# A change to a kernel

A Trainium2 kernel in raw Bass. Each change is traced through the code before it is run; then its result is given, and at the end why.

## The inputs

From the reference program:

~~~python
kernel_name = 'mk_conv_seq_d1_conv_nhwc128_r2_e515cf'
_drawn_inputs = setup_inputs
def setup_inputs(seed: int=0):
    np.random.seed(seed)
    _w = jnp.asarray
    def _rec_inputs():
        import jax
        import jax.numpy as jnp
        _gk = jax.random.key(seed)
        x = -0.0002928 + 1 * jax.random.normal(jax.random.fold_in(_gk, 1), (8, 32, 32, 64), jnp.float32)
        return x
    x = _rec_inputs()
    def _L0_conv_setup():
        import jax, jax.numpy as jnp
        import numpy as np
        GROUPS = 8
        EPS = 1e-05
        def group_norm(x, gamma, beta):
            B, H, W, C = x.shape
            g = GROUPS
            xg = x.reshape(B, H, W, g, C // g)
            mean = jnp.mean(xg, axis=(1, 2, 4), keepdims=True)
            var = jnp.var(xg, axis=(1, 2, 4), keepdims=True)
            xg = (xg - mean) / jnp.sqrt(var + EPS)
            return gamma * xg.reshape(B, H, W, C) + beta
        key = jax.random.key(seed)
        ks = jax.random.split(key, 6)
        B, H, W, C = (8, 32, 32, 64)
        s = 1.0 / np.sqrt(C)
        return {'x': jax.random.normal(ks[0], (B, H, W, C), jnp.float32), 'gamma': jnp.ones((C,), jnp.float32), 'beta': jnp.zeros((C,), jnp.float32), 'wq': jax.random.normal(ks[1], (C, C), jnp.float32) * s, 'bq': jnp.zeros((C,), jnp.float32), 'wk': jax.random.normal(ks[2], (C, C), jnp.float32) * s, 'bk': jnp.zeros((C,), jnp.float32), 'wv': jax.random.normal(ks[3], (C, C), jnp.float32) * s, 'bv': jnp.zeros((C,), jnp.float32), 'wp': jax.random.normal(ks[4], (C, C), jnp.float32) * s, 'bp': jnp.zeros((C,), jnp.float32)}
    _L0_conv_all = _L0_conv_setup()
    _L0_conv_in = {k: v for k, v in _L0_conv_all.items() if k in ('gamma', 'beta', 'wq', 'bq', 'wk', 'bk', 'wv', 'bv', 'wp', 'bp')}
    del _L0_conv_all
    return {'x': x, 'L0_conv_gamma': _L0_conv_in['gamma'], 'L0_conv_beta': _L0_conv_in['beta'], 'L0_conv_wq': _L0_conv_in['wq'], 'L0_conv_bq': _L0_conv_in['bq'], 'L0_conv_wk': _L0_conv_in['wk'], 'L0_conv_bk': _L0_conv_in['bk'], 'L0_conv_wv': _L0_conv_in['wv'], 'L0_conv_bv': _L0_conv_in['bv'], 'L0_conv_wp': _L0_conv_in['wp'], 'L0_conv_bp': _L0_conv_in['bp']}
def setup_inputs(seed=0):
    import zlib
    import numpy as np
    out = dict(_drawn_inputs(seed))
    spreads = {'L0_conv_gamma': (1.0, 0.2),
     'L0_conv_beta': (0.0, 0.1),
     'L0_conv_bq': (0.0, 0.562),
     'L0_conv_bk': (0.0, 0.8),
     'L0_conv_bv': (0.0, 0.1),
     'L0_conv_bp': (0.0, 0.1)}
    factors = {}
    for name, (base, spread) in spreads.items():
        noise = np.random.default_rng([zlib.crc32(name.encode()), seed]).standard_normal(out[name].shape)
        drawn = base * np.exp(spread * noise) if base else spread * noise
        out[name] = jnp.asarray(drawn.astype(out[name].dtype))
    for name, factor in factors.items():
        out[name] = (out[name] * factor).astype(out[name].dtype)
    return out
~~~

## The kernel

This version passes the check below. Parts that the changes do not touch are left out, as marked.

~~~python
import numpy as np
import concourse.bass as bass
from concourse import mybir
from contextlib import ExitStack
def attention_block(nc, x, bp, beta, packed_in, x_turned, out):
    fp32 = mybir.dt.float32
    fp32r = mybir.dt.float32r
    ALU = mybir.AluOpType
    ACT = mybir.ActivationFunctionType
    AX = mybir.AxisListType
    BATCH, HEIGHT, WIDTH, C = x.shape
    PIXELS = HEIGHT * WIDTH
    P = 128
    T = PIXELS // P
    HALF = PIXELS // 2
    PAIRS = T // 2
    DEN_TILES = 4
    ROWS = P // DEN_TILES
    SCALE = float(C) ** -0.5
    EPS = 1e-5
    RING = 3
    SUMS = T - 1
    DMA = 16
    COLUMNS = 5
    CONSTS = 2 * P + COLUMNS
    x_nat = x.rearrange("b h w c -> b (h w) c").rearrange("b (p t) c -> b p (t c)", p=P)
    out_nat = out.rearrange("b h w c -> b (h w) c").rearrange("b (p t) c -> b p (t c)", p=P)
    def in_all_partitions(v):
        return v.rearrange("(o c) -> o c", o=1).to_broadcast([P, C])
    ctx = ExitStack()
    with ctx:
        def sb(name, shape, dt=fp32):
            return ctx.enter_context(nc.sbuf_tensor(name, shape, dt))
        def ps(name, shape):
            return ctx.enter_context(nc.psum_tensor(name, shape, fp32))
        def sem(name):
            return ctx.enter_context(nc.semaphore(name))
# ... lines 38 to 61 left out
        residual = [sb(f"residual{z}", [P, T * C]) for z in range(BATCH)]
# ... lines 63 to 69 left out
        inv_den = sb("inv_den", [P, BATCH, T])
# ... lines 71 to 88 left out
        y_out = [sb(f"y_out{u}", [P, T * C]) for u in range(2)]
        scores = [ps(f"scores{u}", [P, PIXELS]) for u in range(2)]
# ... lines 91 to 98 left out
        max_placed = [sem(f"max_placed{u}") for u in range(2)]
        y_stored = [sem(f"y_stored{u}") for u in range(2)]
# ... lines 101 to 103 left out
        guard_done = sem("guard_done")
# ... lines 105 to 139 left out
        q_first_lo_done = sem("q_first_lo_done")
        q_lo_done = sem("q_lo_done")
        k_first_hi_done = sem("k_first_hi_done")
        k_hi_done = sem("k_hi_done")
        keys_done = sem("keys_done")
        first_step_done = sem("first_step_done")
        step_done = sem("step_done")
        first_lo_done = sem("first_lo_done")
        step_hi_done = sem("step_hi_done")
        step_lo_done = sem("step_lo_done")
        chunk_made = sem("chunk_made")
        max_done = sem("max_done")
        maxT_made = sem("maxT_made")
        maxT_copied = sem("maxT_copied")
        scores_made = sem("scores_made")
        exp_done = sem("exp_done")
        pv_done = sem("pv_done")
        attn_copied = sem("attn_copied")
        sum_done = sem("sum_done")
        last_sum_done = sem("last_sum_done")
        den_made = sem("den_made")
        den_copied = sem("den_copied")
        den_turned = sem("den_turned")
        inv_done = sem("inv_done")
        w_vp_s_done = sem("w_vp_s_done")
        y_made = sem("y_made")
        y_mul_done = sem("y_mul_done")
        y_done = sem("y_done")
        def pixels(ap):
            return ap.rearrange("p (t c) -> p t c", t=T)
        def per_channel(ap):
            return ap.unsqueeze(1).to_broadcast([P, T, C])
        def exists(b):
            return b < BATCH
        def flip_of(b, i):
            return (i + 1) % 2 if b == 0 else i % 2
        MEAN_ROW = slice(2 * P, 2 * P + C)
        GAIN_ROW = slice(2 * P + C, 3 * P)
        FIRST_GAIN_ROW = slice(3 * P, 3 * P + C)
        BIAS_ROW = slice(3 * P + C, 4 * P)
        LAST = BATCH - 1
        block = ctx.enter_context(nc.Block())
        @block.sync
        def _(sp):
            def load_turned(z):
                sp.dma_start(x_T[z][:, :], x_turned[z]).then_inc(xT_loaded[z], DMA)
            def load_x(z):
                sp.dma_start(values[z][:, :], x_nat[z]).then_inc(x_loaded[z], DMA)
            def place_max(p):
                sp.wait_ge(maxT_copied, p)
                if p <= 2:
                    sp.wait_ge(rows_cleared, 2)
                else:
                    sp.wait_ge(scores_made, T * (p - 1))
                for row in (0, C):
                    sp.dma_start(max_rows[p % 2][row:row + 1, :].bitcast(fp32).rearrange("o (t q) -> o t q", t=T),
                                 max_T[p % 2][:, :].bitcast(fp32)).then_inc(max_placed[p % 2], DMA)
            def store(b):
                sp.wait_ge(y_done, b + 1)
                sp.dma_start(out_nat[b], y_out[b % 2][:, :]).then_inc(y_stored[b % 2], DMA)
            load_turned(0)
            sp.dma_start(packed[:, 0:CONSTS], packed_in[:, 0:CONSTS]).then_inc(consts_loaded, DMA)
            load_turned(1)
            sp.dma_start(packed[:, CONSTS:], packed_in[:, CONSTS:]).then_inc(weights_loaded, DMA)
            for of, to in ((bp, bp_all), (beta, beta_all)):
                sp.dma_start(to[:, :], in_all_partitions(of)).then_inc(rows_loaded, DMA)
            load_x(0)
            load_turned(2)
            load_x(1)
            for z in range(3, BATCH):
                load_turned(z)
                load_x(z - 1)
            load_x(LAST)
            for b in range(LAST):
                place_max(b + 1)
                if b > 0:
                    store(b - 1)
            store(LAST - 1)
            for h in range(2):
                half = slice(h * HALF // 2, (h + 1) * HALF // 2)
                sp.wait_ge(y_done, LAST + PAIRS * (h + 1))
                sp.dma_start(out_nat[LAST][:, half], y_out[LAST % 2][:, half]).then_inc(last_stored, DMA)
            sp.wait_ge(y_stored[0], DMA * (BATCH // 2))
            sp.wait_ge(y_stored[1], DMA * (BATCH // 2 - 1))
            sp.wait_ge(last_stored, 2 * DMA)
        @block.gpsimd
        def _(pool):
            def rstd_of(z):
                pool.wait_ge(var_eps_done, z + 1)
                nc.gpsimd.tensor_tensor(rstd[:, z:z + 1], var_eps[:, z:z + 1], minus_half[:, :],
                                        ALU.pow).then_inc(rstd_done, 1)
            def first_steps(s):
                pool.wait_ge(keys_done, s + 1)
                nc.gpsimd.tensor_tensor(step[s][:, :], keys[s][:, P:HALF], keys[s][:, 0:HALF - P],
                                        ALU.subtract).then_inc(first_step_done, 1)
            def split_first(s):
                if s == 0:
                    pool.wait_ge(k_first_hi_done, 1)
                    pool.wait_ge(keys_done, 1)
                else:
                    pool.wait_ge(k_hi_done, s)
                if s >= RING:
                    pool.wait_ge(scores_made, T * (s - RING + 1))
                nc.gpsimd.tensor_tensor(first_lo[s % RING][:, :], keys[s % 2][:, 0:P],
                                        k_hi[s % RING][:, 0:P].bitcast(fp32), ALU.subtract).then_inc(first_lo_done, 1)
            def split_step(s):
                pool.wait_ge(step_hi_done, s + 1)
                nc.gpsimd.tensor_tensor(step_lo[s % RING][:, :], step[s % 2][:, :],
                                        step_hi[s % RING][:, :].bitcast(fp32), ALU.subtract).then_inc(step_lo_done, 1)
            def sum_probs(b, i):
                if i == 1:
                    pool.wait_ge(exp_done, T * b + 2)
                    if b >= 2:
                        pool.wait_ge(den_made, b - 1)
                    so_far = probs[0]
                else:
                    pool.wait_ge(exp_done, T * b + i + 1)
                    pool.wait_ge(sum_done, SUMS * b + i - 1)
                    so_far = prob_sum[b % 2]
                nc.gpsimd.tensor_tensor(prob_sum[b % 2][:, :], so_far[:, :], probs[i][:, :],
                                        ALU.add).then_inc(sum_done, 1)
            nc.gpsimd.memset(minus_half[:, :], -0.5).then_inc(half_done, 1)
            pool.wait_ge(half_done, 1)
            nc.gpsimd.memset(max_rows[0][:, :].bitcast(fp32), 0.0).then_inc(rows_cleared, 1)
            nc.gpsimd.memset(max_rows[1][:, :].bitcast(fp32), 0.0).then_inc(rows_cleared, 1)
            rstd_of(0)
            pool.wait_ge(rows_loaded, 2 * DMA)
            nc.gpsimd.tensor_tensor(beta_bp[:, :], beta_all[:, :], bp_all[:, :], ALU.add).then_inc(beta_bp_done, 1)
            rstd_of(1)
            first_steps(0)
# ... lines 270 to 291 left out
        def _(act):
            def sum_turned(z):
                act.wait_ge(xT_loaded[z], DMA)
                if z > 1:
                    act.wait_ge(sum_T_done, z - 1)
                nc.scalar.activation(unused[0][:, :], x_T[z][:, :], ACT.Copy,
                                     accum_out=sum_T[:, z:z + 1]).then_inc(sum_T_done, 1)
            def copy_mean(z):
                act.wait_ge(mean_made, z + 1)
                if z == 3:
                    act.wait_ge(var_eps_done, z)
                if z > 3:
                    act.wait_ge(den_made, z - 3)
                nc.scalar.copy(minus_mean[:, z:z + 1], misc[:, 2 * P:2 * P + 1]).then_inc(mean_done, 1)
            def sum_squares(z):
                if z < 2:
                    act.wait_ge(first_mean_done, z + 1)
                else:
                    act.wait_ge(mean_done, z - 1)
                if z > 0:
                    act.wait_ge(squares_done, z)
                nc.scalar.activation(unused[1][:, :], x_T[z][:, :], ACT.Square, bias=minus_mean[:, z:z + 1],
                                     accum_out=square_sum[:, z:z + 1]).then_inc(squares_done, 1)
            def gain_of(s):
                act.wait_ge(rstd_done, s + 1)
                nc.scalar.activation(gain_col[:, s:s + 1], rstd[:, s:s + 1], ACT.Identity,
                                     scale=gamma_col).then_inc(gain_done, 1)
            def round_q(s, x_half, made_in):
                half = slice(x_half * HALF, (x_half + 1) * HALF)
                if x_half == 0:
                    act.wait_ge(q_made, s + 1)
                nc.scalar.activation(q_hi[s % RING][:, half], made_in, ACT.Identity,
                                     bias=bias_q[:, 0:1]).then_inc(q_hi_done, 1)
            def copy_keys(s, made_in):
                act.wait_ge(k_made, s + 1)
                if s == 0:
                    act.wait_ge(k_first_hi_done, 1)
                if s >= 2:
                    act.wait_ge(first_lo_done, s - 1)
                nc.scalar.activation(keys[s % 2][:, :], made_in, ACT.Identity,
                                     bias=bias_k[:, 0:1]).then_inc(keys_done, 1)
            def round_k(s):
                act.wait_ge(keys_done, s + 1)
                nc.scalar.copy(k_hi[s % RING][:, :], keys[s % 2][:, :]).then_inc(k_hi_done, 1)
            def round_step(s):
                if s < 2:
                    act.wait_ge(first_step_done, s + 1)
                else:
                    act.wait_ge(step_done, s - 1)
                nc.scalar.copy(step_hi[s % RING][:, :], step[s % 2][:, :]).then_inc(step_hi_done, 1)
            def exp_tile(b, i):
                act.wait_ge(scores_made, T * b + i + 1)
                if b > 0:
                    act.wait_ge(pv_done, T * (b - 1) + i + 1)
                    act.wait_ge(sum_done, SUMS * (b - 1) + max(i, 1))
                nc.scalar.activation(probs[i][:, :], scores[flip_of(b, i)][:, :], ACT.Exp,
                                     scale=SCALE).then_inc(exp_done, 1)
            def copy_attn(b):
                act.wait_ge(pv_done, T * b + T)
                if b >= 2:
                    act.wait_ge(y_made, b - 1)
                nc.scalar.copy(attn_T[b % 2][:, :], attn[:, :]).then_inc(attn_copied, 1)
            def copy_den(b, made_in):
                act.wait_ge(den_made, b + 1)
                if b >= 2:
                    act.wait_ge(den_turned, b - 1)
                nc.scalar.copy(den_rows[b % 2][:, :], made_in[:, 0:PIXELS // DEN_TILES]).then_inc(den_copied, 1)
            def scale_w_vp(b):
                if b >= 2:
                    act.wait_ge(y_made, b - 1)
                if b == 0:
                    act.wait_ge(first_gain_done, 1)
                else:
                    act.wait_ge(gain_done, b)
                nc.scalar.activation(w_vp_s[b % 2][:, :], w_vp[:, :], ACT.Identity,
                                     scale=gain_col[:, b:b + 1]).then_inc(w_vp_s_done, 1)
            act.wait_ge(ones_done, 1)
            nc.scalar.activation(table_use[:, :], ones[:, 0:1], ACT.Exp)
            act.wait_ge(consts_loaded, DMA)
            nc.scalar.activation(minus_identity[:, :], identity, ACT.Identity, scale=-1.0).then_inc(minus_identity_done, 1)
            sum_squares(0)
            sum_turned(1)
# ... lines 374 to 397 left out
            nc.scalar.activation(xn[1][:, :], centred_T[:, :], ACT.Identity,
                                 scale=gain_col[:, 1:2]).then_inc(second_xn_done, 1)
            round_step(0)
            sum_turned(2)
# ... lines 402 to 407 left out
            for b in range(BATCH):
# ... lines 409 to 421 left out
                if exists(z):
                    copy_mean(z)
                if b == LAST:
                    scale_w_vp(b - 1)
                if b > 0:
                    copy_den(b - 1, misc)
                exp_tile(b, 4)
                if b == 0:
                    gain_of(s)
                if exists(z):
                    sum_squares(z)
                exp_tile(b, 5)
                if 0 < b < LAST:
                    scale_w_vp(b - 1)
                exp_tile(b, 6)
                exp_tile(b, 7)
                if exists(s):
                    round_q(s, 0, scores[1][:, 0:HALF])
                    copy_keys(s, scores[0][:, 0:HALF])
                    round_q(s, 1, scores[1][:, HALF:PIXELS])
                    round_k(s)
                    round_step(s)
            scale_w_vp(LAST)
            copy_den(LAST, wide)
            act.wait_ge(pv_done, T * BATCH)
            for h in range(2):
                half = slice(h * HALF // 2, (h + 1) * HALF // 2)
                nc.scalar.copy(attn_T[LAST % 2][:, half], attn[:, half]).then_inc(attn_copied, 1)
        @block.vector
        def _(dve):
            def add_eps(z, minus_variance):
                dve.wait_ge(var_made, z + 1)
                if z >= 3:
                    dve.wait_ge(maxT_made, z - 2)
                nc.vector.tensor_scalar(var_eps[:, z:z + 1], minus_variance, -1.0, EPS, ALU.mult,
                                        ALU.add).then_inc(var_eps_done, 1)
            def normalise(s):
                dve.wait_ge(gain_done, s)
                dve.wait_ge(mean_done, s - 1)
                dve.wait_ge(q_made, s - 1)
                dve.wait_ge(k_made, s - 1)
                nc.vector.tensor_scalar(xn[s % 2][:, :], x_T[s][:, :], minus_mean[:, s:s + 1], gain_col[:, s:s + 1],
                                        ALU.add, ALU.mult).then_inc(xn_done, 1)
            def centre(s):
                dve.wait_ge(x_loaded[s], DMA)
                if s == 0:
                    dve.wait_ge(first_mean_row_made, 1)
                else:
                    dve.wait_ge(rows_made, s)
                    if s >= 2:
                        dve.wait_ge(den_turned, s - 1)
                nc.vector.tensor_tensor(pixels(values[s][:, :]), pixels(values[s][:, :]), per_channel(misc[:, MEAN_ROW]),
                                        ALU.add).then_inc(centred_done, 1)
            def scale(s):
                dve.wait_ge(rows_made, max(s, 1))
                dve.wait_ge(centred_done, s + 1)
                gain_row = misc[:, FIRST_GAIN_ROW if s == 0 else GAIN_ROW]
                nc.vector.tensor_tensor(pixels(residual[s][:, :]), pixels(values[s][:, :]), per_channel(gain_row),
                                        ALU.mult).then_inc(scaled_done, 1)
            def add_bias(s):
                dve.wait_ge(scaled_done, s + 1)
                nc.vector.tensor_tensor(pixels(residual[s][:, :]), pixels(residual[s][:, :]),
                                        per_channel(misc[:, BIAS_ROW]), ALU.add).then_inc(residual_done, 1)
            def split_q(s, x_half, made_in):
                half = slice(x_half * HALF, (x_half + 1) * HALF)
                dve.wait_ge(q_hi_done, 2 * s + x_half + 1)
                nc.vector.scalar_tensor_tensor(q_lo[s % RING][:, half], made_in, bias_q[:, 0:1],
                                               q_hi[s % RING][:, half].bitcast(fp32), ALU.add,
                                               ALU.subtract).then_inc(q_lo_done, 1)
            def key_steps(s):
                dve.wait_ge(keys_done, s + 1)
                dve.wait_ge(step_lo_done, s - 1)
                nc.vector.scalar_tensor_tensor(step[s % 2][:, :], scores[0][:, P:HALF], bias_k[:, 0:1],
                                               keys[s % 2][:, 0:HALF - P], ALU.add,
                                               ALU.subtract).then_inc(step_done, 1)
            def reduce_chunk(p, j, made_in):
                if not exists(p):
                    return
                dve.wait_ge(chunk_made, T * p + j + 1)
                nc.vector.reduce_max(chunk_max[:, p, j:j + 1], made_in[:, :], AX.X).then_inc(max_done, 1)
            def copy_maxT(p):
                dve.wait_ge(maxT_made, p)
                if p >= 3:
                    dve.wait_ge(max_placed[p % 2], 2 * DMA * ((p - 1) // 2))
                nc.vector.tensor_copy(max_T[p % 2][:, :], misc[0:T, 0:P]).then_inc(maxT_copied, 1)
            def invert(b, made_in):
                dve.wait_ge(den_turned, b + 1)
                turned = made_in[:, 0:2 * P:ROWS].rearrange("p (k a c) -> p k a c", k=2, a=2)
                nc.vector.reciprocal(inv_den[:, b, :].rearrange("p (c k a) -> p k a c", c=2, k=2),
                                     turned).then_inc(inv_done, 1)
            def divide(b):
                dve.wait_ge(y_made, b + 1)
                dve.wait_ge(inv_done, b + 1)
                nc.vector.tensor_tensor(pixels(misc[:, :]), pixels(misc[:, :]),
                                        inv_den[:, b, :].unsqueeze(2).to_broadcast([P, T, C]),
                                        ALU.mult).then_inc(y_mul_done, 1)
            def finish(b):
                dve.wait_ge(y_mul_done, b + 1)
                dve.wait_ge(residual_done, b + 1)
                if b >= 2:
                    dve.wait_ge(y_stored[b % 2], DMA * (b // 2))
                nc.vector.tensor_tensor(y_out[b % 2][:, :], misc[:, :], residual[b][:, :],
                                        ALU.add).then_inc(y_done, 1)
            def sum_last(b, i):
                if i == 1:
                    dve.wait_ge(exp_done, T * b + 2)
                    dve.wait_ge(den_made, b - 1)
                    so_far = probs[0]
                else:
                    dve.wait_ge(exp_done, T * b + i + 1)
                    dve.wait_ge(last_sum_done, i - 1)
                    so_far = prob_sum[b % 2]
                nc.vector.tensor_tensor(prob_sum[b % 2][:, :], so_far[:, :], probs[i][:, :],
                                        ALU.add).then_inc(last_sum_done, 1)
            nc.vector.memset(ones[:, :], 1.0).then_inc(ones_done, 1)
            nc.vector.memset(minus_ones[:, :], -1.0).then_inc(minus_done, 1)
            nc.vector.memset(w_vp[:, :], 0.0).then_inc(zeros_done, 1)
            dve.wait_ge(minus_done, 1)
            nc.vector.tensor_copy(guard[:, :], minus_ones[:, :]).then_inc(guard_done, 1)
            dve.wait_ge(xT_loaded[0], DMA)
            nc.vector.reduce_sum(sum_T[:, 0:1], x_T[0][:, :], AX.X).then_inc(first_sum_done, 1)
            dve.wait_ge(mean_made, 1)
            nc.vector.tensor_copy(minus_mean[:, 0:1], attn[:, 0:1]).then_inc(first_mean_done, 1)
            add_eps(0, attn[:, 1:2])
            dve.wait_ge(consts_loaded, DMA)
            dve.wait_ge(rstd_done, 1)
            nc.vector.tensor_tensor(gain_col[:, 0:1], rstd[:, 0:1], gamma_col, ALU.mult).then_inc(first_gain_done, 1)
            dve.wait_ge(first_mean_done, 1)
            dve.wait_ge(first_gain_done, 1)
            nc.vector.tensor_scalar(xn[0][:, :], x_T[0][:, :], minus_mean[:, 0:1], gain_col[:, 0:1],
                                    ALU.add, ALU.mult).then_inc(first_xn_done, 1)
            dve.wait_ge(mean_made, 2)
            dve.wait_ge(biases_made, 1)
            nc.vector.tensor_copy(minus_mean[:, 1:2], wide[:, HALF + 2:HALF + 3]).then_inc(first_mean_done, 1)
            nc.vector.tensor_tensor(bias_q[:, :], wide[:, HALF:HALF + 1], bq_col, ALU.add).then_inc(bias_qk_done, 1)
            nc.vector.tensor_tensor(bias_k[:, :], wide[:, HALF + 1:HALF + 2], bk_col, ALU.add).then_inc(bias_qk_done, 1)
            dve.wait_ge(beta_bp_done, 1)
            dve.wait_ge(bias_out_made, 1)
            nc.vector.tensor_tensor(bias_out[:, :], wide[:, P:P + C], beta_bp[:, :], ALU.add).then_inc(bias_out_done, 1)
            dve.wait_ge(bias_qk_done, 2)
            dve.wait_ge(k_made, 1)
            nc.vector.tensor_scalar(k_hi[0][:, :], attn[:, :], bias_k[:, 0:1], None, ALU.add).then_inc(k_first_hi_done, 1)
            centre(0)
            add_eps(1, wide[:, HALF + 3:HALF + 4])
# ... lines 566 to 570 left out
            for b in range(LAST):
# ... lines 572 to 591 left out
                if b == 0:
                    scale(0)
                reduce_chunk(p, 5, wide)
                if b == 0:
                    add_bias(0)
                scale(p)
                reduce_chunk(p, 6, wide)
                add_bias(p)
                reduce_chunk(p, 7, wide)
                if exists(z):
                    add_eps(z, misc[:, 2 * P:2 * P + 1])
                copy_maxT(p)
                if exists(s):
                    split_q(s, 0, scores[1][:, 0:HALF])
                    key_steps(s)
                    split_q(s, 1, scores[1][:, HALF:PIXELS])
            b = LAST
            divide(b - 2)
            finish(b - 2)
            for i in range(1, 5):
                sum_last(b, i)
            invert(b - 1, misc)
            for i in range(5, T):
                sum_last(b, i)
            divide(b - 1)
            finish(b - 1)
            invert(b, wide[:, HALF:PIXELS])
            dve.wait_ge(inv_done, BATCH)
            dve.wait_ge(residual_done, BATCH)
            dve.wait_ge(y_stored[b % 2], DMA * (b // 2))
            for t in range(T):
                h, k = divmod(t, PAIRS)
                dve.wait_ge(y_made, b + 1 + h)
                nc.vector.scalar_tensor_tensor(y_out[b % 2][:, t * C:(t + 1) * C],
                                               scores[0][:, h * HALF + k * C:h * HALF + (k + 1) * C], inv_den[:, b, t:t + 1],
                                               residual[b][:, t * C:(t + 1) * C], ALU.mult, ALU.add).then_inc(y_done, 1)
        @block.tensor
        def _(pe):
            def column_halves():
                return slice(0, C), slice(C, P)
            def group_mean(z, to):
                for cols in column_halves():
                    product = nc.tensor.matmul(to[cols, :], minus_mean_of_group[:, cols], sum_T[:, z:z + 1], start=True,
                                               stop=True)
                product.then_inc(mean_made, 1)
            def group_variance(z, to):
                for cols in column_halves():
                    product = nc.tensor.matmul(to[cols, :], minus_mean_of_group[:, cols], square_sum[:, z:z + 1],
                                               start=True, stop=True)
                product.then_inc(var_made, 1)
            def in_row(col, to):
                return nc.tensor.matmul(to, col.to_broadcast([C, P]), identity[0:C, 0:C], start=True, stop=True)
            def rows_of(p):
                if p == 1:
                    in_row(gain_col[0:C, 0:1], misc[:, FIRST_GAIN_ROW])
                in_row(minus_mean[0:C, p:p + 1], misc[:, MEAN_ROW])
                in_row(gain_col[0:C, p:p + 1], misc[:, GAIN_ROW])
                nc.tensor.matmul(misc[:, BIAS_ROW], identity[0:C, 0:1].to_broadcast([C, P]), bias_out[0:C, :], start=True,
                                 stop=True).then_inc(rows_made, 1)
            def project_k(s, to):
                for cols in column_halves():
                    product = nc.tensor.matmul(to[cols, :], wk2[:, cols], xn[s % 2][:, :], start=True, stop=True)
                product.then_inc(k_made, 1)
            def project_q(s, to):
                for x_half in range(2):
                    rows = slice(x_half * C, (x_half + 1) * C)
                    product = nc.tensor.matmul(to[x_half], wq2[rows, :], xn[s % 2][rows, :], start=True, stop=True)
                product.then_inc(q_made, 1)
            def max_chunk(p, j, to):
                chunk = slice(j * P, (j + 1) * P)
                for r in range(2):
                    rows, half = slice(r * C, (r + 1) * C), slice(r * HALF, (r + 1) * HALF)
                    product = nc.tensor.matmul(to[:, half], q_hi[p % RING][rows, chunk], k_hi[p % RING][rows, :],
                                               start=True, stop=True)
                product.then_inc(chunk_made, 1)
            def next_max_chunk(p, j):
                if not exists(p):
                    return
                if j == 0:
                    pe.wait_ge(q_hi_done, 2 * p + 2)
                    pe.wait_ge(k_hi_done, p)
                pe.wait_ge(max_done, T * p + j)
                max_chunk(p, j, wide)
            def transpose_max(p):
                pe.wait_ge(max_done, T * p + T)
                nc.tensor.matmul(misc[0:T, 0:P], chunk_max[:, p, :], identity, start=True,
                                 stop=True).then_inc(maxT_made, 1)
            def score_terms(b, i, terms, final):
                tt, flip = i // 2, flip_of(b, i)
                u = b % RING
                for x_half, r, term in [(x, x ^ flip, term) for term in terms for x in range(2)]:
                    rows, half = slice(r * C, (r + 1) * C), slice(x_half * HALF, (x_half + 1) * HALF)
                    queries = (q_hi[u], q_hi[u], q_lo[u], max_rows[b % 2])[term]
                    if tt == 0:
                        weights = (k_hi[u][rows, 0:P], first_lo[u][rows, :], k_hi[u][rows, 0:P], guard[rows, :])[term]
                    else:
                        tile = slice((tt - 1) * P, tt * P)
                        weights = (step_hi[u][rows, tile], step_lo[u][rows, tile], step_hi[u][rows, tile])[term]
                    product = nc.tensor.matmul(scores[flip][:, half], weights, queries[rows, half],
                                               start=(tt == 0 and term == 0), stop=(final and term == terms[-1]),
                                               skip_group_check=True)
                if final:
                    product.then_inc(scores_made, 1)
            def subtract_first_max(i, chunks):
                for j in chunks:
                    pe.wait_ge(max_done, j + 1)
                    product = nc.tensor.matmul(scores[flip_of(0, i)][:, j * P:(j + 1) * P],
                                               chunk_max[:, 0, j:j + 1].to_broadcast([P, P]), minus_identity[:, :],
                                               start=False, stop=(j == T - 1), skip_group_check=True)
                    if j == T - 1:
                        product.then_inc(scores_made, 1)
            def buffer_free(b, i):
                p = b + 1
                if i >= 2:
                    pe.wait_ge(exp_done, T * b + i - 1)
                elif b == 1:
                    pe.wait_ge(exp_done, T)
                else:
                    pe.wait_ge(exp_done, T * b + i - 1)
                if i == 0 and exists(p):
                    pe.wait_ge(keys_done, p + 1)
                    pe.wait_ge(step_done, p - 1)
                if i == 1 and exists(p):
                    pe.wait_ge(q_lo_done, 2 * p)
            def first_tiles(b):
                pe.wait_ge(first_lo_done, b + 1)
                pe.wait_ge(q_lo_done, 2 * b)
                if b == 1:
                    pe.wait_ge(guard_done, 1)
                buffer_free(b, 0)
                score_terms(b, 0, (0, 1, 2), False)
                pe.wait_ge(max_placed[b % 2], 2 * DMA * ((b + 1) // 2))
                score_terms(b, 0, (3,), True)
                buffer_free(b, 1)
                score_terms(b, 1, (0, 1, 2, 3), True)
            def next_tile(b, i):
                if i == 2:
                    pe.wait_ge(step_lo_done, b + 1)
                buffer_free(b, i)
                score_terms(b, i, (0, 1, 2), True)
            def weigh_values(b, i):
                tt, flip = i // 2, flip_of(b, i)
                pe.wait_ge(exp_done, T * b + i + 1)
                if i == 0:
                    pe.wait_ge(centred_done, b + 1)
                    if b > 0:
                        pe.wait_ge(attn_copied, b)
                    else:
                        pe.wait_ge(q_lo_done, 1)
                for x_half in range(2):
                    t = 2 * tt + (x_half ^ flip)
                    product = nc.tensor.matmul(attn[x_half * C:(x_half + 1) * C, :], values[b][:, t * C:(t + 1) * C],
                                               probs[i][:, x_half * HALF:(x_half + 1) * HALF], start=(i == 0),
                                               stop=(i == T - 1), skip_group_check=True)
                product.then_inc(pv_done, 1)
            def denominators(b, term, to):
                n = PIXELS // DEN_TILES
                for g in range(DEN_TILES):
                    product = nc.tensor.matmul(to[g * ROWS:(g + 1) * ROWS, 0:n], ones[:, 0:ROWS],
                                               term[:, g * n:(g + 1) * n], start=True, stop=True)
                product.then_inc(den_made, 1)
            def turn_denominators(b, to):
                pe.wait_ge(den_copied, b + 1)
                for k in range(2):
                    turned = nc.tensor.transpose(to[:, k * P:(k + 1) * P], den_rows[b % 2][:, k * P:(k + 1) * P], identity)
                turned.then_inc(den_turned, 1)
            def project_outcome(b):
                pe.wait_ge(attn_copied, b + 1)
                pe.wait_ge(w_vp_s_done, b + 1)
                for tt in range(PAIRS):
                    for cols in column_halves():
                        queries = slice(tt * P + cols.start, tt * P + cols.stop)
                        product = nc.tensor.matmul(misc[cols, tt * P:(tt + 1) * P], attn_T[b % 2][:, queries],
                                                   w_vp_s[b % 2][:, :], start=True, stop=True)
                product.then_inc(y_made, 1)
            def keep_warm(to, products):
                for _ in range(products):
                    nc.tensor.matmul(to[:, 0:P], ones[:, :], ones[:, :], start=True, stop=True)
            pe.wait_ge(ones_done, 1)
            keep_warm(scores[1], 6)
            pe.wait_ge(consts_loaded, DMA)
            pe.wait_ge(first_sum_done, 1)
            group_mean(0, attn[:, 0:1])
# ... lines 775 to 779 left out
            group_variance(0, attn[:, 1:2])
            pe.wait_ge(weights_loaded, DMA)
            for rows in column_halves():
                nc.tensor.matmul(wide[rows, 0:C], w_v_turned, w_p, start=True, stop=True)
            nc.tensor.matmul(wide[:, HALF:HALF + 1], wq2[0:C, :], beta_col[0:C, :], start=True, stop=True)
            nc.tensor.matmul(wide[:, HALF + 1:HALF + 2], wk2, beta_col, start=True, stop=True).then_inc(biases_made, 1)
            pe.wait_ge(sum_T_done, 1)
            group_mean(1, wide[:, HALF + 2:HALF + 3])
            pe.wait_ge(w_vp_done, 2)
            nc.tensor.matmul(wide[:, P:P + C], beta_col[0:C, :].to_broadcast([C, P]), w_vp[0:C, 0:C], start=True, stop=False)
            nc.tensor.matmul(wide[:, P:P + C], bv_col[0:C, :].to_broadcast([C, P]), w_p, start=False,
                             stop=True).then_inc(bias_out_made, 1)
            pe.wait_ge(var_eps_done, 1)
            pe.wait_ge(first_xn_done, 1)
# ... lines 794 to 811 left out
            pe.wait_ge(max_done, 3)
            max_chunk(0, 4, scores[0])
            pe.wait_ge(max_done, 4)
            max_chunk(0, 5, wide)
            pe.wait_ge(second_xn_done, 1)
            pe.wait_ge(keys_done, 1)
            project_k(1, attn[:, :])
            pe.wait_ge(max_done, 5)
            max_chunk(0, 6, scores[0])
            pe.wait_ge(q_first_done, 2)
            pe.wait_ge(q_first_lo_done, 2)
            pe.wait_ge(first_lo_done, 1)
            score_terms(0, 0, (0, 1, 2), False)
            pe.wait_ge(sum_T_done, 2)
            pe.wait_ge(centred_done, 1)
            group_mean(2, misc[:, 2 * P:2 * P + 1])
            pe.wait_ge(max_done, 6)
            max_chunk(0, 7, wide)
            pe.wait_ge(keys_done, 2)
            pe.wait_ge(mean_done, 1)
            project_q(1, (attn[:, :], misc[:, :]))
            pe.wait_ge(minus_identity_done, 1)
            subtract_first_max(0, range(0, 8))
            score_terms(0, 1, (0, 1, 2), False)
            next_max_chunk(1, 0)
            subtract_first_max(1, range(0, 8))
            for b in range(LAST):
                p, s, z = b + 1, b + 2, b + 3
                if b > 0:
                    next_max_chunk(p, 0)
                    first_tiles(b)
                next_max_chunk(p, 1)
                next_tile(b, 2)
                next_tile(b, 3)
                next_max_chunk(p, 2)
                weigh_values(b, 0)
                weigh_values(b, 1)
                if b == 0:
                    pe.wait_ge(q_lo_done, 2)
                elif b == 1:
                    pe.wait_ge(var_eps_done, 4)
                    pe.wait_ge(maxT_copied, 1)
                else:
                    pe.wait_ge(y_done, b - 1)
                if exists(z):
                    pe.wait_ge(sum_T_done, z)
                    group_mean(z, misc[:, 2 * P:2 * P + 1])
                if b == 0:
                    pe.wait_ge(squares_done, 3)
                    group_variance(2, misc[:, 2 * P + 1:2 * P + 2])
                if b > 0:
                    pe.wait_ge(sum_done, SUMS * b)
                    denominators(b - 1, prob_sum[(b - 1) % 2], misc)
                next_max_chunk(p, 3)
                next_tile(b, 4)
# ... lines 867 to 869 left out
                    pe.wait_ge(mean_done, z - 1)
                if b == 0:
                    pe.wait_ge(bias_out_done, 1)
                    pe.wait_ge(var_eps_done, 3)
                else:
                    pe.wait_ge(den_copied, b)
                pe.wait_ge(gain_done, p)
                rows_of(p)
                if b > 0:
                    turn_denominators(b - 1, misc)
                weigh_values(b, 2)
                weigh_values(b, 3)
                next_max_chunk(p, 5)
                next_tile(b, 6)
                next_tile(b, 7)
                next_max_chunk(p, 6)
                weigh_values(b, 4)
                weigh_values(b, 5)
                next_max_chunk(p, 7)
                if exists(s):
                    pe.wait_ge(xn_done, s - 1)
                    pe.wait_ge(exp_done, T * b + T)
                    project_q(s, (scores[1][:, 0:HALF], scores[1][:, HALF:PIXELS]))
                    project_k(s, scores[0][:, 0:HALF])
                pe.wait_ge(residual_done, p + 1)
                if b > 0:
                    pe.wait_ge(inv_done, b)
                if exists(z):
                    pe.wait_ge(squares_done, z + 1)
                    group_variance(z, misc[:, 2 * P:2 * P + 1])
                transpose_max(p)
                weigh_values(b, 6)
                weigh_values(b, 7)
                if b > 0:
                    pe.wait_ge(maxT_copied, p)
                    if exists(z):
                        pe.wait_ge(var_eps_done, z + 1)
                    project_outcome(b - 1)
            b = LAST
            first_tiles(b)
            next_tile(b, 2)
            next_tile(b, 3)
            weigh_values(b, 0)
            pe.wait_ge(y_done, b - 1)
            pe.wait_ge(sum_done, SUMS * b)
            denominators(b - 1, prob_sum[(b - 1) % 2], misc)
            next_tile(b, 4)
            next_tile(b, 5)
            weigh_values(b, 1)
            weigh_values(b, 2)
            turn_denominators(b - 1, misc)
            next_tile(b, 6)
            next_tile(b, 7)
            weigh_values(b, 3)
            weigh_values(b, 4)
            weigh_values(b, 5)
            pe.wait_ge(inv_done, b)
            project_outcome(b - 1)
            pe.wait_ge(last_sum_done, SUMS)
            denominators(b, prob_sum[b % 2], wide)
            weigh_values(b, 6)
            weigh_values(b, 7)
            turn_denominators(b, wide[:, HALF:PIXELS])
            pe.wait_ge(w_vp_s_done, b + 1)
            for h in range(2):
                pe.wait_ge(attn_copied, b + 1 + h)
                for k in range(2):
                    tt = 2 * h + k
                    product = nc.tensor.matmul(scores[0][:, h * HALF + k * P:h * HALF + (k + 1) * P],
                                               attn_T[b % 2][:, tt * P:(tt + 1) * P], w_vp_s[b % 2][:, :], start=True,
                                               stop=True)
                product.then_inc(y_made, 1)
def kernel(**inputs):
    import numpy as _np
    import concourse.bacc as _bacc
    from concourse import mybir as _mybir
    from concourse.bass_utils import run_bass_kernel_spmd as _run
    nc = _bacc.Bacc("TRN2", target_bir_lowering=False, num_devices=1)
    of = {name.removeprefix("L0_conv_"): _np.ascontiguousarray(a) for name, a in inputs.items()}
    channels = of["x"].shape[-1]
    identity = _np.eye(2 * channels, dtype=_np.float32)
    wq_four = _np.concatenate([_np.concatenate([of["wq"], of["wq"]], axis=1)] * 2)
    nothing = _np.zeros_like(of["wk"])
    wk_blocks = _np.concatenate([_np.concatenate([of["wk"], nothing], axis=1),
                                 _np.concatenate([nothing, of["wk"]], axis=1)])
    group = _np.arange(2 * channels) % channels // 8
    share = -1.0 / (of["x"].shape[1] * of["x"].shape[2] * 8)
    minus_mean_of_group = _np.where(group[:, None] == group[None, :], share, 0.0).astype(_np.float32)
    turned = _np.concatenate([of["wv"].T, of["wp"]], axis=1)
    columns = [_np.concatenate([of[name], of[name]])[:, None] for name in ("gamma", "beta", "bq", "bk", "bv")]
    of["packed"] = _np.concatenate([identity, minus_mean_of_group] + columns
                                   + [wq_four, wk_blocks, _np.concatenate([turned, turned])], axis=1)
    images, pixels = of["x"].shape[0], of["x"].shape[1] * of["x"].shape[2]
    of["x_turned"] = _np.ascontiguousarray(
        of["x"].reshape(images, 2 * channels, pixels // (4 * channels), 2, channels).transpose(0, 3, 4, 2, 1)
    ).reshape(images, 2 * channels, pixels // 2)
    arrays, args = {}, []
    for name in ("x", "bp", "beta", "packed", "x_turned"):
        arrays[f"in_{name}_dram"] = of[name]
        args.append(nc.dram_tensor(f"in_{name}_dram", of[name].shape, _mybir.dt.from_np(of[name].dtype),
                                   kind="ExternalInput").ap())
    shape = of["x"].shape
    out = nc.dram_tensor("out_0_dram", shape, _mybir.dt.float32, kind="ExternalOutput").ap()
    attention_block(nc, *args, out)
    r = _run(nc, [arrays], core_ids=[0])
    return r.results[0]["out_0_dram"]
~~~

## The check

Each version is built for the chip and then run in the instruction-level simulator with its race detector on. The run must end, and the outputs must be finite and agree with the reference within bounds. A version can fail by a data race, a semaphore race, a deadlock, NaN or inf, wrong values, a read of memory that it has not written, or a refusal by the build. The simulator fills memory that was never written with NaN and refuses most reads of bytes that still belong to an earlier tile.

## Change 1, to the kernel above

~~~diff
--- before.py
+++ after.py
@@ -165,6 +165,8 @@
         y_made = sem("y_made")
         y_mul_done = sem("y_mul_done")
         y_done = sem("y_done")
+        y_scaled = sem("y_scaled")
+        last_y_made = sem("last_y_made")
         def pixels(ap):
             return ap.rearrange("p (t c) -> p t c", t=T)
         def per_channel(ap):
@@ -447,6 +449,12 @@
             for h in range(2):
                 half = slice(h * HALF // 2, (h + 1) * HALF // 2)
                 nc.scalar.copy(attn_T[LAST % 2][:, half], attn[:, half]).then_inc(attn_copied, 1)
+            act.wait_ge(inv_done, BATCH)
+            for t in range(PAIRS, T):
+                act.wait_ge(last_y_made, t // 2 + 1)
+                nc.scalar.activation(y_out[LAST % 2][:, t * C:(t + 1) * C],
+                                     scores[0][:, t // PAIRS * HALF + t % PAIRS * C:t // PAIRS * HALF + (t % PAIRS + 1) * C],
+                                     ACT.Identity, scale=inv_den[:, LAST, t:t + 1]).then_inc(y_scaled, 1)
         @block.vector
         def _(dve):
             def add_eps(z, minus_variance):
@@ -619,12 +627,16 @@
             dve.wait_ge(inv_done, BATCH)
             dve.wait_ge(residual_done, BATCH)
             dve.wait_ge(y_stored[b % 2], DMA * (b // 2))
-            for t in range(T):
+            for t in range(PAIRS):
                 h, k = divmod(t, PAIRS)
-                dve.wait_ge(y_made, b + 1 + h)
+                dve.wait_ge(last_y_made, t // 2 + 1)
                 nc.vector.scalar_tensor_tensor(y_out[b % 2][:, t * C:(t + 1) * C],
                                                scores[0][:, h * HALF + k * C:h * HALF + (k + 1) * C], inv_den[:, b, t:t + 1],
                                                residual[b][:, t * C:(t + 1) * C], ALU.mult, ALU.add).then_inc(y_done, 1)
+            late = slice(PAIRS * C, T * C)
+            dve.wait_ge(y_scaled, T - PAIRS)
+            nc.vector.tensor_tensor(y_out[b % 2][:, late], y_out[b % 2][:, late], residual[b][:, late],
+                                    ALU.add).then_inc(y_done, PAIRS)
         @block.tensor
         def _(pe):
             def column_halves():
@@ -713,17 +725,18 @@
                     pe.wait_ge(step_done, p - 1)
                 if i == 1 and exists(p):
                     pe.wait_ge(q_lo_done, 2 * p)
-            def first_tiles(b):
-                pe.wait_ge(first_lo_done, b + 1)
-                pe.wait_ge(q_lo_done, 2 * b)
-                if b == 1:
-                    pe.wait_ge(guard_done, 1)
-                buffer_free(b, 0)
-                score_terms(b, 0, (0, 1, 2), False)
-                pe.wait_ge(max_placed[b % 2], 2 * DMA * ((b + 1) // 2))
-                score_terms(b, 0, (3,), True)
-                buffer_free(b, 1)
-                score_terms(b, 1, (0, 1, 2, 3), True)
+            def start_tile(b, i):
+                if i == 0:
+                    pe.wait_ge(first_lo_done, b + 1)
+                    pe.wait_ge(q_lo_done, 2 * b)
+                buffer_free(b, i)
+                score_terms(b, i, (0, 1, 2), False)
+            def subtract_max(b, i):
+                if i == 0:
+                    if b == 1:
+                        pe.wait_ge(guard_done, 1)
+                    pe.wait_ge(max_placed[b % 2], 2 * DMA * ((b + 1) // 2))
+                score_terms(b, i, (3,), True)
             def next_tile(b, i):
                 if i == 2:
                     pe.wait_ge(step_lo_done, b + 1)
@@ -839,7 +852,9 @@
                 p, s, z = b + 1, b + 2, b + 3
                 if b > 0:
                     next_max_chunk(p, 0)
-                    first_tiles(b)
+                    for i in range(2):
+                        start_tile(b, i)
+                        subtract_max(b, i)
                 next_max_chunk(p, 1)
                 next_tile(b, 2)
                 next_tile(b, 3)
@@ -891,6 +906,9 @@
                     pe.wait_ge(exp_done, T * b + T)
                     project_q(s, (scores[1][:, 0:HALF], scores[1][:, HALF:PIXELS]))
                     project_k(s, scores[0][:, 0:HALF])
+                if p == LAST:
+                    start_tile(p, 0)
+                    start_tile(p, 1)
                 pe.wait_ge(residual_done, p + 1)
                 if b > 0:
                     pe.wait_ge(inv_done, b)
@@ -906,7 +924,8 @@
                         pe.wait_ge(var_eps_done, z + 1)
                     project_outcome(b - 1)
             b = LAST
-            first_tiles(b)
+            subtract_max(b, 0)
+            subtract_max(b, 1)
             next_tile(b, 2)
             next_tile(b, 3)
             weigh_values(b, 0)
@@ -938,7 +957,7 @@
                     product = nc.tensor.matmul(scores[0][:, h * HALF + k * P:h * HALF + (k + 1) * P],
                                                attn_T[b % 2][:, tt * P:(tt + 1) * P], w_vp_s[b % 2][:, :], start=True,
                                                stop=True)
-                product.then_inc(y_made, 1)
+                    product.then_inc(last_y_made, 1)
 def kernel(**inputs):
     import numpy as _np
     import concourse.bacc as _bacc
~~~

### Trace

1. The hunks in order.
 - New semaphores `y_scaled`, `last_y_made`.
 - ACT tail: waits `inv_done`, then for t=4..7 scales scores[0] into y_out[1] and increments `y_scaled`.
 - DVE tail: t=0..3 stay fused, now on `last_y_made`. One late `tensor_tensor` adds the residual to y_out[1] columns 256..511 and increments `y_done` by 4.
 - PE: `first_tiles` is split into `start_tile` and `subtract_max`. The loop for b=1..6 calls them in pairs. At p == LAST, `start_tile(7, 0)` and `start_tile(7, 1)` run inside trip b=6, and only `subtract_max` remains in the last part.
 - PE tail: `last_y_made` is incremented once per tt instead of `y_made` once per h.

2. Sizes: T=8, HALF=512, PAIRS=4, LAST=7, and y_out[7 % 2] is y_out[1]. scores[0] is 1024 fp32 wide, which is 4 KiB or two banks: columns 0..511 (bank A) and 512..1023 (bank B).

3. Does the split keep b=1..6 unchanged? For i=0 the order is `first_lo_done`, `q_lo_done`, `buffer_free`, terms 0-2, the max wait, term 3. For i=1 it is `buffer_free`, terms 0-2, term 3. `guard_done` moves to just before guard's first use in term 3. The matmuls are the same in number and order.

4. Can the early tiles of image 7 hang in trip b=6?
 - `start_tile(7, 0)` needs `first_lo_done` 8, `q_lo_done` 14 and `exp_done` 55.
 - `start_tile(7, 1)` needs `exp_done` 56. Since exists(8) is false, there are no key waits.
 - q_lo of image 7 comes from DVE's `split_q(7, ..)` at the end of b=5.
 - Exp (6,7) needs `scores_made` 56 (tile 7 of image 6, already issued), `pv_done` 48 and `sum_done` 42, all from image 5's work.
 - Ahead of it, ACT's `scale_w_vp(5)` needs `y_made` 4, which `project_outcome(3)` gave in trip 4.
 
 No wait there points at later PE work, as far as the printed lines show.

5. Are the buffers right? flip_of(7,0)=0 and flip_of(7,1)=1. Exp 55 is tile (6,6), which read scores[0]; exp 56 is (6,7), which read scores[1]. Both are free. project_q and project_k for s=8 do not exist. The matmuls between the start and the subtraction go to misc and attn, which are other banks, so the has_written bits of the open groups stay set. Term 3 uses start=False and adds correctly. `max_placed[1]` needs 2*16*4=128; SP places images 1, 3, 5 and 7 there, 32 each. `scores_made` comes only with the final term, so its count still holds.

6. Tail counts. PE increments `last_y_made` at tt=0,1,2,3, giving 1..4. Slice t sits at column h*512 + k*64, and tt covers columns of t=2tt and 2tt+1, so `t // 2 + 1` names the right product: t=0 waits 1, t=3 waits 2, t=4 waits 3, t=7 waits 4. The last `y_made` wait now wants only 7, in `divide(6)`, and project_outcome supplies it. `y_done` goes 7, 8..11, then 15. SP waits 11 for the first half and 15 for the second, so these agree.

7. Operands of the ACT instruction: PSUM in, SBUF out, and a [128,1] fp32 scale column `inv_den[:, 7, t:t+1]`, all legal. inv_den is written by `invert(7)`, and `inv_done` >= 8 orders it. The DVE add has both inputs in SBUF at partition 0 and waits for `y_scaled` 4.

8. Who else still uses y_out[1] when ACT writes it? `store(5)` issues a DMA that reads y_out[1] and increments `y_stored[1]`, to 48 at completion. Before the change the only writer was DVE, behind `dve.wait_ge(y_stored[b % 2], DMA * (b // 2))`, which is 48. ACT now writes columns 256..511 after `act.wait_ge(inv_done, BATCH)` and `last_y_made` only. DVE's `invert(b, ...)` raises `inv_done` to 8 before DVE reaches the `y_stored` wait, so nothing of that wait is carried. `finish(5)` waits for `y_stored[1]` 32 (stores 1 and 3) and `finish(6)` waits on `y_stored[0]`. PE waits on no `y_stored` in this tail. No chain therefore runs from store(5)'s completion to ACT's write: a write after read with no order.

9. Does finer signalling leave PE and its readers in one bank? PE issues tt=0 into columns 0..127 with an increment, then tt=1 into columns 128..255 with no wait between. Both are in bank A. DVE may read columns 0..63 once `last_y_made` is 1, while tt=1 writes the same bank on the same partitions. The old code incremented only after both k, so bank A was finished before DVE read it. ACT's t=4 has the same fault in bank B: it starts at 3 while tt=3 writes columns 640..767. The Trainium skill's PSUM page states that a TensorE write and a reader of one bank and quadrant collide even at disjoint columns, and that the hardware does not arbitrate.

10. Does this kernel elsewhere keep disjoint columns apart? In `copy_mean`, `act.wait_ge(den_made, z - 3)` holds ACT's read of misc column 256 until the matmuls into columns 0..255 have ended. That wait has no use by bytes and fits only the bank rule. DVE (bank A) and ACT (bank B) do not collide with each other, and PE's h=1 writes bank B while DVE reads A, so the remaining pairs are clean.

11. Weighing. Values, counts and liveness hold by the printed lines. Two unordered pairs stand on every schedule: PE's tt=1 write against DVE's read in bank A (likewise tt=3 against ACT in bank B), and ACT's write of y_out[1] against store(5)'s read. The bank conflict is likely to be reported first, and the missing `y_stored` order stands independently of it. The forecast is a data race.

Verdict before the run: it fails with a data race (chance of passing: 4 in 100).

### Result

The version failed with a data race.

~~~text
PsumBankConflict: PSUM bank conflict (core 0): DVE READ(scores0) and the earlier PE WRITE(scores0) both use PSUM bank 0, partitions 0-31, and nothing orders them: the earlier instruction is PE instruction #898 and engine DVE is only synchronized with PE instructions through #897.
Prior Instruction I-2587 :  PE Matmult out=[dt.float32@scores0_set+128:[[1024, 128], [1, 128]]] in=[dt.float32@w_vp_s1_set:[[128, 128], [1, 128]], dt.float32@attn_T1_set+128:[[512, 128], [1, 128]]] start_tensor_calc=True stop_tensor_calc=True tile_size=(128, 128) tile_position=(0, 0)  update:S[last_y_made]++1
Current Instruction I-1253 : DVE TensorScalarPtr wait:S[last_y_made]>=1 out=[dt.float32@y_out1_set:[[512, 128], [1, 64]]] in=[dt.float32@scores0_set:[[1024, 128], [1, 64]], dt.float32@inv_den_set+56:[[64, 128], [1, 1]], dt.float32@residual7_set:[[512, 128], [1, 64]]] op0=AluOpType.mult reverse0=False op1=AluOpType.add reverse1=False apply_transpose=False is_tensor_scalar_addr=False is_scalar_tensor_tensor=True is_tensor_tensor_scan=False negate_second_output=False  update:S[y_done]++1
~~~

## Trying a fix

Step 9 found it: #898 is PE's tt=1 product into column 128, and DVE's t=0 read, waiting for `last_y_made` 1, is ordered only through #897, tt=0. ACT's t=4 and t=5 repeat it in bank B. Step 8's missing `y_stored[1]` wait also needs mending.

~~~diff
--- before.py
+++ after.py
@@ -451,6 +451,7 @@
                 nc.scalar.copy(attn_T[LAST % 2][:, half], attn[:, half]).then_inc(attn_copied, 1)
             act.wait_ge(inv_done, BATCH)
+            act.wait_ge(y_stored[LAST % 2], DMA * (LAST // 2))
             for t in range(PAIRS, T):
-                act.wait_ge(last_y_made, t // 2 + 1)
+                act.wait_ge(last_y_made, PAIRS)
                 nc.scalar.activation(y_out[LAST % 2][:, t * C:(t + 1) * C],
                                      scores[0][:, t // PAIRS * HALF + t % PAIRS * C:t // PAIRS * HALF + (t % PAIRS + 1) * C],
@@ -630,5 +631,5 @@
             for t in range(PAIRS):
                 h, k = divmod(t, PAIRS)
-                dve.wait_ge(last_y_made, t // 2 + 1)
+                dve.wait_ge(last_y_made, PAIRS // 2 * (h + 1))
                 nc.vector.scalar_tensor_tensor(y_out[b % 2][:, t * C:(t + 1) * C],
                                                scores[0][:, h * HALF + k * C:h * HALF + (k + 1) * C], inv_den[:, b, t:t + 1],
~~~

DVE now waits for 2, after both writes to bank A, and ACT for 4, after both to bank B. PE's remaining increments follow the counted ones. ACT also waits for `y_stored[1]` 48, which stores 1, 3 and 5 supply without needing ACT's tail. The early tiles of image 7 touch free buffers by the printed waits. What remains is a second fault that the first one hid, perhaps resting on left-out lines; that looks unlikely. Chance of passing: 91 in 100.

The patched version passed the check.

The pass confirms the bank waits at 2 and 4, and the early tiles. The patched version was not run on a chip. The patch cures the conflict and gives up the per-product overlap: counts 1 and 3 of `last_y_made` now release nobody. DVE fused multiply-add and ACT scaling stay split. The `y_stored` wait was not run alone. That the early tiles meet free buffers rests partly on left-out loop lines.

## Why change 1 failed

The deciding rule is in the message and in the Trainium skill's PSUM page: two engines may not use one bank and quadrant at once, even at disjoint columns. In the passing kernel the increment on `y_made` came after both products of a half, which protected these lines. By that page a chip can be harmed: where the two accesses overlap in time, `PSUM_COLLISION` is raised and colliding reads mostly return wrong data.

The trace in hindsight. Step 9 decided it, and the message names its DVE pair. The ACT pair of step 9 (tt=3 against t=4) follows the same arithmetic but is not named by the message. Step 8's second fault, ACT overwriting y_out[1] before store(5) has completed, was not run alone. The patched version does not have it. Step 4 leaned partly on left-out loop lines, and steps 5 and 10 on left-out declarations of misc and attn. The later pass, with the early tiles kept, supports steps 4 and 5.

To carry over. When a semaphore is made finer so that a reader starts after the first of several matmuls, check whether any matmul that the reader's wait does not cover, and that nothing else orders against the read, writes the same PSUM bank and quadrant, whatever its columns. When a buffer's writer moves to another engine, check that everything the old writer waited for is still ordered before the new writer's access, by a wait of its own or through a wait that it already has.
